# A change to a kernel

A Trainium2 kernel in raw Bass. Each change is traced through the code before it is run; then its result is given, and at the end why.

## The inputs

From the reference program:

~~~python
kernel_name = 'mk_conv_preact_d2_conv_nchw128_r4_5c31e9'
~~~

The reference program's inputs, by name, type and shape:

~~~text
x: float32 [4, 32, 64, 64]
L0_conv_conv_a_w: float32 [16, 32, 3, 3]
L0_conv_conv_a_b: float32 [16]
L0_conv_conv_b_w: float32 [16, 32, 3, 3]
L0_conv_conv_b_b: float32 [16]
L0_conv_bn_a_gamma: float32 [16]
L0_conv_bn_a_beta: float32 [16]
L0_conv_bn_a_mean: float32 [16]
L0_conv_bn_a_var: float32 [16]
L0_conv_bn_b_gamma: float32 [16]
L0_conv_bn_b_beta: float32 [16]
L0_conv_bn_b_mean: float32 [16]
L0_conv_bn_b_var: float32 [16]
L0_conv_att_a_w: float32 [1, 18, 1, 1]
L0_conv_att_a_b: float32 [1]
L0_conv_att_b_w: float32 [1, 18, 1, 1]
L0_conv_att_b_b: float32 [1]
L0_conv_att_bn_a_gamma: float32 [1]
L0_conv_att_bn_a_beta: float32 [1]
L0_conv_att_bn_a_mean: float32 [1]
L0_conv_att_bn_a_var: float32 [1]
L0_conv_att_bn_b_gamma: float32 [1]
L0_conv_att_bn_b_beta: float32 [1]
L0_conv_att_bn_b_mean: float32 [1]
L0_conv_att_bn_b_var: float32 [1]
L0_conv_attn_a_w: float32 [1, 4, 3, 3]
L0_conv_attn_b_w: float32 [1, 4, 3, 3]
L0_conv_scale1: float32 []
L0_conv_scale2: float32 []
L1_conv_offset_w: float32 [18, 32, 3, 3]
L1_conv_offset_b: float32 [18]
L1_conv_mod_w: float32 [9, 32, 3, 3]
L1_conv_mod_b: float32 [9]
L1_conv_weight: float32 [32, 32, 3, 3]
L1_conv_bias: float32 [32]
L1_conv_gamma: float32 [32]
L1_conv_beta: float32 [32]
~~~

## The kernel

This version passes the check below. Parts that the changes do not touch are left out, as marked.

~~~python
import concourse.bass as bass
from concourse import mybir
from contextlib import ExitStack
import numpy as np
B, C, H, W = 4, 32, 64, 64
NPIX = H * W
KK = 9
BR = C // 2
P128 = B * C
PAD_T = 2
XR, XC = H + 6, W + 2
AR = H + 2
CH_ROWS = 8
NCH = H // CH_ROWS
HH = H // 2
NQ = HH // CH_ROWS
NT = B * HH
NOFF = 27
NCOL = B * NOFF
NATT = B * 2
NPOS = 4
MAP_ROWS = 3 * C
NPART = 3
NXP = NPART * B
SELK = NXP * 2 + 2
KW = KK * C
G3 = 3 * C
GW = KK * G3
ZPIECE = 10
ZLEAD = 6
ZSLOTS = HH + ZLEAD
X_ENDS = (0, 2, 4, 6, 7, 8)
BR_EPS, ATT_EPS, GN_EPS, BN_EPS = 1e-3, 1e-5, 1e-5, 1e-5
BANK = 512
CREDIT = 4
V_CB, V_GAMMA, V_BETA, V_MEAN, V_VAR, V_ATTW, V_SCALE, V_DBIAS, V_DGAMMA, V_DBETA = range(10)
A_WGH, A_WGW, A_B, A_GAMMA, A_BETA, A_MEAN, A_VAR = range(7)
def conv_deform_kernel(nc, d, scratch, out):
    f32 = mybir.dt.float32
    bf16 = mybir.dt.bfloat16
    ALU = mybir.AluOpType
    ACT = mybir.ActivationFunctionType
    AX = mybir.AxisListType
    ds = bass.ds
    ctx = ExitStack()
    with ctx:
        def sb(name, shape, dt=f32):
            return ctx.enter_context(nc.sbuf_tensor(name, shape, dt))
        def sem(name):
            return ctx.enter_context(nc.semaphore(name))
        x_sb = sb("x_sb", [P128, NPIX])
        xpad = sb("xpad", [P128, XR, XC])
        wz = sb("wz", [P128, B, KW])
        vec = sb("vec", [P128, 10])
        attp = sb("attp", [MAP_ROWS, 7, 2])
        attt = sb("attt", [MAP_ROWS, 2, 3, 2])
        attu = sb("attu", [MAP_ROWS, 2, 3, 2])
        rowm = sb("rowm", [MAP_ROWS, 5])
        attm = sb("attm", [P128, MAP_ROWS])
        attw = sb("attw", [P128, MAP_ROWS])
        offb = sb("offb", [P128, NCOL])
        rbias = sb("rbias", [P128, 3])
        warm = sb("warm", [P128, 6])
        avg4 = sb("avg4", [P128, P128])
        identf = sb("identf", [P128, P128])
        identh = sb("identh", [P128, P128], bf16)
        sel = sb("sel", [SELK, B + 1, P128], bf16)
        small = sb("small", [P128, 64])
        stats = sb("stats", [P128, NCH, 6])
# ... lines 70 to 85 left out
        zreg = sb("zreg", [P128, ZSLOTS, KW])
        preg = sb("preg", [P128, KK * HH * W], bf16)
        areg = sb("areg", [P128, 2 * B * CH_ROWS * XC])
        wreg = sb("wreg", [P128, NPIX // 2])
        sreg = sb("sreg", [P128, 4 * 3 * 2 * W + KK * NCOL])
        w0 = wreg[0:3 * C, 0:3 * C].rearrange("p (x o) -> p x o", x=3)
        def xrep_of(flat):
            return flat[0:3 * C, :].rearrange("p (b n) -> p b n", b=B)
        REP = B * CH_ROWS * XC
        free_p = preg[:, 2 * NPIX:2 * NPIX + 4 * REP].bitcast(f32)
        xrep = [xrep_of(v) for v in (
            hx[:, :, :, :].rearrange("p a k x -> p (a k x)")[:, 0:REP],
            prod[:, :, :].rearrange("p a n -> p (a n)")[:, 0:REP],
            offs[:, :, :].rearrange("p y n -> p (y n)")[:, 0:REP],
            hy[:, :, :].rearrange("p n r -> p (n r)")[:, 0:REP],
            areg[:, 0:REP], areg[:, REP:2 * REP],
            free_p[:, 0:REP], free_p[:, REP:2 * REP])]
        blkm = wreg[0:MAP_ROWS, KK * P128:(KK + 2) * P128].rearrange("p (s m) -> p s m", s=2)
        mapw = wreg[0:MAP_ROWS, (KK + 2) * P128:(KK + 5) * P128].rearrange("p (x m) -> p x m", x=3)
        tpart = wreg[:, :].bitcast(bf16)
        far_x = wreg[:, 0:6 * P128].rearrange("p (i k m) -> p i k m", i=2, k=3)
        far_z = wreg[:, 6 * P128:6 * P128 + 2 * KW].rearrange("p (i k o) -> p k i o", i=2, k=KK)
        far_p = wreg[:, 6 * P128 + 2 * KW:6 * P128 + 4 * KW].rearrange("p (k i o) -> p k i o", k=KK, i=2)
        stage = sreg[:, 0:12 * P128].rearrange("p (s x n) -> p s x n", s=4, x=3)
        woff = sreg[:, 12 * P128:12 * P128 + KK * NCOL].rearrange("p (k n) -> p k n", k=KK)
        xs_sb = sreg[:, 0:ZSLOTS * P128 // 2].bitcast(bf16)
        z_sb = zreg
        zflat = zreg[:, :, :].rearrange("p a n -> p (a n)")
        attrep = zflat[0:MAP_ROWS, 0:AR * AR].rearrange("p (r x) -> p r x", x=AR)
        wz_rep = zflat[:, 2 * AR * AR:2 * AR * AR + KW]
        wz_rest = zflat[:, 2 * AR * AR + KW:2 * AR * AR + 2 * KW]
        wz_parts = zflat[:, 2 * AR * AR + 2 * KW:2 * AR * AR + 3 * KW + KW // 2].bitcast(bf16)\
            .rearrange("p (q n) -> p q n", q=3)
        xparts = zflat[:, ZSLOTS * KW - NPART * ZSLOTS * W:ZSLOTS * KW].bitcast(bf16)\
            .rearrange("p (q n) -> p q n", q=NPART)
        xrest = areg[:, 0:ZPIECE * P128]
        out_t = zflat[:, 0:NPIX]
        f_sb = preg[:, 0:2 * NPIX].bitcast(f32)
        px = preg[0:SELK, :].rearrange("p (k n) -> p k n", k=KK)
# ... lines 125 to 130 left out
        ps = ctx.enter_context(nc.psum_tensor("ps", [P128, 8 * BANK], f32))
        x_loaded = [sem(f"x_loaded{i}") for i in range(len(X_ENDS) - 1)]
        xrep_ready = [sem(f"xrep_ready{c}") for c in range(NCH)]
        xrep_last = [sem(f"xrep_last{c}") for c in range(NCH)]
        zeroed = sem("zeroed")
        w0_loaded = sem("w0_loaded")
        params_loaded = sem("params_loaded")
        map_loaded = sem("map_loaded")
        late_loaded = sem("late_loaded")
        vchain = sem("vchain")
        st_ready = sem("st_ready")
        pool_turns = sem("pool_turns")
        load_turns = sem("load_turns")
        pe_turns = sem("pe_turns")
        warmed = sem("warmed")
        warm_in = sem("warm_in")
        root_in = sem("root_in")
        root_done = sem("root_done")
        x1_ready = sem("x1_ready")
        rbias_ready = sem("rbias_ready")
        xpad_zeroed = sem("xpad_zeroed")
        attpad_zeroed = sem("attpad_zeroed")
        norm1 = sem("norm1")
        bn0_ready = sem("bn0_ready")
        attw_ready = sem("attw_ready")
        mapw_ready = sem("mapw_ready")
        conv_ready = sem("conv_ready")
        f_ready = sem("f_ready")
        att_ready = sem("att_ready")
        att_saved = sem("att_saved")
        pos_loaded = sem("pos_loaded")
        att_shifted = sem("att_shifted")
        map_ready = sem("map_ready")
# ... lines 164 to 220 left out
        def per_tile(ap):
            return ap.rearrange("p (y b k) -> p y b k", y=HH, b=B)
        HALF = W // 2
        ZH = KW // 2
        def dist_ps(bank):
            return ps[:, bank * BANK:(bank + 2) * BANK].rearrange("p (h n) -> p h n", h=2)[:, :, 0:KK * HALF]
        def zt_ps(bank):
            return ps[:, bank * BANK:(bank + 2) * BANK].rearrange("p (h n) -> p h n", h=2)\
                [:, :, KK * HALF:KK * HALF + ZH]
        PAIR_BANKS = (0, 6)
        TAPS = (range(0, BANK // G3), range(BANK // G3, KK))
        def g_ps(u, h):
            at = (2 + 2 * u + h) * BANK
            return ps[:, at:at + len(TAPS[h]) * G3].rearrange("p (k r o) -> p k r o", r=3, o=C)
# ... lines 235 to 237 left out
        def z_ps(u, bank=6):
            return ps[:, (bank + u) * BANK:(bank + u) * BANK + KW]
        LEAD_BANKS = (6, 6, 2, 2, 6, 6)
        def pair(row):
            return xpad[:, ds(row, 2, step=HH), :]
        def col(i, n=P128):
            return small[0:n, i:i + 1]
        MV, RSTD, BS, BB, MV2, RSTD2, MVB, SQ, MEANB, DB, SC, SH, T0, T1 = \
            0, 2, 3, 4, 5, 7, 8, 10, 11, 12, 14, 15, 16, 17
        ROOT_IN, ROOT_OUT, ROOT_TMP = 40, 44, 48
        PX_DMAS = 2 * KK
        NLATE = 2 * B + 5
        NREP = C * 3
        REPLEN = CH_ROWS * XC
        LOADS = [(q * CH_ROWS + (ZLEAD if q else 0), (q + 1) * CH_ROWS + ZLEAD) for q in range(NQ)]
        PIECES = [(q * ZPIECE, min((q + 1) * ZPIECE, ZSLOTS)) for q in range(NQ)]
        FIRST = 5
        NORM1 = NCH // 2 + 1
        block = ctx.enter_context(nc.Block())
        def replicate(eng, c, b):
            for dy in range(3):
                r = c * CH_ROWS + PAD_T - 1 + dy
                eng.dma_start(xrep[c][dy * C:(dy + 1) * C, b, :],
                              xpad[b * C:(b + 1) * C, r:r + CH_ROWS, :].rearrange("c r x -> c (r x)"))\
                    .then_inc((xrep_last if b == B - 1 else xrep_ready)[c], 16)
        FAR = H + 2
        FAR1 = 128
        def far_rows(eng, tile, turn):
            tiles, turns, code = (eng.alloc_register(n) for n in ("far_tiles", "far_turn", "far_code"))
            eng.reg_mov(tiles, 0)
            eng.reg_mov(turns, 0)
            eng.reg_load(code, next_far[0:1, 0:1])
            with eng.While(lambda: eng.snap(code, min_val=0, max_val=NT * FAR1) < NT * FAR1):
# ... lines 271 to 273 left out
                y, b = eng.snap(t // B, min_val=0, max_val=HH - 1), eng.snap(t % B, min_val=0, max_val=B - 1)
                tile(b, y, eng.snap(tiles, min_val=0, max_val=NT))
                eng.reg_add(tiles, tiles, 1)
                with eng.Fori(1, reach_t + 1) as e:
# ... lines 278 to 281 left out
        def _(sync):
            for i, (c0, c1) in enumerate(zip(X_ENDS[:-1], X_ENDS[1:])):
                sync.dma_start(x_sb[:, c0 * BANK:c1 * BANK], d["x"][:, c0 * BANK:c1 * BANK])\
                    .then_inc(x_loaded[i], 16)
            for dy in range(3):
                sync.dma_start(w0[dy * C:(dy + 1) * C, :, :], d["w0"][:, 3 * dy:3 * dy + 3, :])\
                    .then_inc(w0_loaded, 16)
            for i in range(4):
                sync.dma_start(wz_rep[i * C:(i + 1) * C, :], d["wz"]).then_inc(wz_loaded, 16)
            sync.wait_ge(zeroed, 2)
            sync.wait_ge(attpad_zeroed, 1)
            for dy in range(3):
                at = dy * C + NATT
                sync.dma_start(zflat[at:at + NPOS, 0:AR * AR], d["pos"][dy]).then_inc(pos_loaded, 16)
            for b in range(B):
                s = slice(b * C, (b + 1) * C)
                sync.dma_start(woff[s, :, b * NOFF:(b + 1) * NOFF], d["woff"]).then_inc(late_loaded, 16)
            for c in range(NCH):
                sync.wait_ge(norm1, (c + 1) // 2 + 1)
                replicate(sync, c, 0)
                replicate(sync, c, 1)
            for b in range(B):
                s = slice(b * C, (b + 1) * C)
                sync.dma_start(wz[s, b, :], d["wz"]).then_inc(late_loaded, 16)
            sync.dma_start(offb[:, :], d["offb"]).then_inc(late_loaded, 16)
            sync.dma_start(avg4[:, :], d["avg4"]).then_inc(late_loaded, 16)
            sync.dma_start(identf[:, :], d["identf"]).then_inc(late_loaded, 16)
            sync.dma_start(identh[:, :], d["identh"].bitcast(bf16)).then_inc(late_loaded, 16)
            sync.dma_start(sel[:, :, :], d["sel"].bitcast(bf16)).then_inc(late_loaded, 16)
            sync.wait_ge(sig_used, NCH + CREDIT)
            sync.dma_start(px[SELK - 2:SELK, :, :], d["prow"].bitcast(bf16)).then_inc(px_ready, 16)
            def store_parts(q):
                sync.wait_ge(xparts_ready, 2 * (q + 1))
                for b in range(B):
                    sync.dma_start(scratch.rearrange("(b q c) f -> b c q f", b=B, q=NPART)
                                   [b, :, :, PIECES[q][0] * P128:PIECES[q][1] * P128],
                                   xparts[b * C:(b + 1) * C, :, PIECES[q][0] * P128:PIECES[q][1] * P128])\
                        .then_inc(xparts_stored, 16)
            def load_piece(b, q):
                f0, f1 = LOADS[q][0] * P128, LOADS[q][1] * P128
                rows = scratch.rearrange("(b r) f -> b r f", b=B)[ds(b, 1), :, f0:f1]\
                    .rearrange("b r f -> (b r) f")
                sync.dma_start(xs_sb[0:NPART * C, f0:f1], rows).then_inc(xs_loaded, 16)
                sync.dma_start(xs_sb[NPART * C:P128, f0:f1], rows[0:C, :]).then_inc(xs_loaded, 16)
            def regroup_offsets(q):
                n = CH_ROWS * W
                sync.wait_ge(px_ready, 16 * (1 + q * PX_DMAS))
                sync.wait_ge(tp_saved, q + 1 + CREDIT)
                for g in range(2):
                    for k in range(KK):
                        sync.dma_start(px[g * NXP:(g + 1) * NXP, k, q * n:(q + 1) * n],
                                       tpart[k * NXP:(k + 1) * NXP,
                                             g * HH * W + q * n:g * HH * W + (q + 1) * n])\
                            .then_inc(px_ready, 16)
# ... lines 336 to 359 left out
                sync.dma_start(out[:, c * BANK:(c + 1) * BANK], x_sb[:, c * BANK:(c + 1) * BANK])\
                    .then_inc(stored, 16)
            sync.wait_ge(stored, 16 * NCH)
        @block.gpsimd
        def _(pool):
            pool.memset(xpad[:, :, :], 0.0).then_inc(xpad_zeroed, 1)
            pool.memset(attrep, 0.0).then_inc(attpad_zeroed, 1)
            pool.memset(woff[:, :, :], 0.0).then_inc(zeroed, 1)
            pool.memset(wz[:, :, :], 0.0).then_inc(zeroed, 1)
            for c in range(NCH):
                pool.wait_ge(norm1, (c + 1) // 2 + 1)
                replicate(pool, c, 3)
            def stage_row(slot, row):
                for dx in range(3):
                    pool.tensor_copy(stage[:, slot, dx, :].rearrange("p (g x) -> p g x", g=2),
                                     pair(row)[:, :, dx:dx + W]).then_inc(row_staged, 1)
            pool.wait_ge(norm2, 2)
            for row in (2, 3, 4):
                pool.wait_ge(off_ready, row - 2 + CREDIT)
                stage_row(row % 4, row + PAD_T)
            pool.wait_ge(norm2, 4)
            with pool.Fori(1, HH // 4) as iy:
                y = iy * 4
                for u in range(4):
                    pool.wait_ge(off_ready, y + (u - 1 + CREDIT))
                    pool.sem_inc(pool_turns, 1)
                    stage_row((u + 1) % 4, y + (u + 1 + PAD_T))
            far_row = pool.alloc_register("far_row")
            def far_stage(b, y, row, n):
                pool.wait_ge(far_zmade, n + CREDIT)
                pool.sem_inc(pool_turns, 1)
                for i in range(2):
                    for ky in range(3):
                        for g in range(2):
                            at = y + (g * HH + ky - 1 + PAD_T) + (row * -1 if i else row)
                            pool.reg_alu(far_row, at + FAR, FAR + PAD_T - 1, ALU.max)
                            pool.reg_alu(far_row, far_row, FAR + PAD_T + H, ALU.min)
                            pool.reg_alu(far_row, far_row, FAR, ALU.subtract)
                            r = pool.snap(far_row, min_val=PAD_T - 1, max_val=PAD_T + H)
                            copy = pool.tensor_copy(far_x[:, i, ky, g * W:(g + 1) * W],
                                                    xpad[:, ds(r, 1), 1:1 + W]
                                                    .rearrange("p a x -> p (a x)"))
                copy.then_inc(far_staged, 1)
            pool.wait_ge(reach_ready, 2)
            pool.wait_ge(px_ready, 16 * (1 + NQ * PX_DMAS))
            far_rows(pool, lambda b, y, n: None, far_stage)
        @block.tensor
        def _(pe):
            pe.wait_ge(w0_loaded, 16 * 3)
            def conv_chunk(c, u):
                pe.wait_ge(xrep_ready[c], 16 * 3 * (B - 1))
                pe.wait_ge(xrep_last[c], 16 * 3)
                rows = xrep[c].rearrange("p b (r x) -> p b r x", x=XC)
                for dx in range(3):
                    for b in range(B):
                        mm = pe.matmul(ps[b * C:(b + 1) * C, u * BANK:(u + 1) * BANK], w0[:, dx, :],
                                       rows[:, b, :, dx:dx + W], start=dx == 0, stop=dx == 2,
                                       tile_position=(0, b * C))
                mm.then_inc(conv_ready, 1)
            def att_chunk(c, u):
                pe.wait_ge(f_ready, c + (1 + CREDIT))
                pe.wait_ge(att_saved, 2 * c + (CREDIT - 2))
                if c >= 2:
                    pe.wait_ge(att_shifted, c - 1)
                pe.matmul(ps[0:MAP_ROWS, (2 + u) * BANK:(3 + u) * BANK], attw[:, :],
                          f_sb[:, ds(c * BANK, BANK)], start=True, stop=True).then_inc(att_ready, 1)
            def map_chunk(c, u):
                last = min(c + 2, NCH)
                pe.wait_ge(att_saved, 2 * last + CREDIT)
                pe.wait_ge(att_shifted, last)
                pe.wait_ge(sig_ready, c + (CREDIT - 1))
                for dx in range(3):
                    mm = pe.matmul(ps[:, (4 + u) * BANK:(5 + u) * BANK], mapw[:, dx, :],
                                   attrep[:, c * CH_ROWS + 1:(c + 1) * CH_ROWS + 1, dx:dx + W],
                                   start=dx == 0, stop=dx == 2)
                mm.then_inc(map_ready, 1)
            conv_chunk(0, 0)
            pe.wait_ge(attw_ready, 1)
            for c in range(NCH - 1):
# ... lines 439 to 441 left out
                if c == 2:
                    pe.wait_ge(mapw_ready, 1)
                    pe.wait_ge(pos_loaded, 16 * 3)
                if c >= 2:
                    map_chunk(c - 2, c % 2)
# ... lines 447 to 449 left out
            def keep_clock(n):
                for _ in range(n):
                    pe.matmul(ps[:, 7 * BANK:8 * BANK], mapw[:, 0, :],
                              attrep[:, 0:CH_ROWS, 0:W], start=True, stop=True)
            pe.wait_ge(late_loaded, 16 * NLATE)
            def distance(b, y, bank=0):
                w = sel[:, ds(b, 1), :].rearrange("p a n -> p (a n)")
                for h in range(2):
                    mm = pe.matmul(dist_ps(bank)[:, h, :], w, px[:, :, ds(y * W + h * HALF, HALF)],
                                   start=True, stop=True)
                mm.then_inc(dist_made, 1)
            def conv_quarter(q, between=None):
                for u in range(CH_ROWS):
                    if between and u == 4:
# ... lines 464 to 466 left out
                    for t in range(KK):
                        if t == 2 * KK // 3:
                            if isinstance(rows, int) and rows == 0:
                                pe.wait_ge(second_staged, 3)
                            else:
                                pe.wait_ge(row_staged, rows)
                        mm = pe.matmul(ps[:, (u % 4) * BANK:(u % 4) * BANK + NCOL],
                                       stage[:, (u + t // 3 - 1) % 4, t % 3, :],
                                       woff[:, t, :], start=t == 0, stop=t == KK - 1)
                    mm.then_inc(off_ready, 1)
            def parts_quarter(q):
                pe.wait_ge(parts_ready, q + 1)
                pe.wait_ge(tp_saved, q + CREDIT)
                for i in range(CH_ROWS):
                    mm = pe.transpose(tp_ps[:, i * P128:(i + 1) * P128],
                                      parts[:, ds(q * CH_ROWS + i, 1), :, :, :]
                                      .rearrange("p y k q b -> p (y k q b)"), identh[:, :])
                mm.then_inc(tp_ready, 1)
# ... lines 485 to 494 left out
            def second():
                pe.wait_ge(dist_ready, 2)
                distance(0, 1, 6)
            conv_quarter(NQ - 1, second)
            parts_quarter(NQ - 2)
            def keep_clock_short(n):
                for _ in range(n):
                    pe.matmul(ps[:, 5 * BANK:6 * BANK], identh[0:SELK, :], px[:, 0, 0:BANK],
                              start=True, stop=True)
            keep_clock_short(2)
            pe.wait_ge(reach_in, NQ)
            pe.wait_ge(dist_ready, 3)
            pe.transpose(ps[:, 6 * BANK:6 * BANK + P128], reach[:, :], identf[:, :]).then_inc(reach_t, 1)
            keep_clock_short(5)
            parts_quarter(NQ - 1)
# ... lines 510 to 513 left out
            def z_row(n, u, bank=6):
                for i in range(2):
                    mm = pe.matmul(z_ps(u, bank), xs_sb[:, ds(n * P128, P128)], wzp[:, i, :],
                                   start=i == 0, stop=i == 1)
                return mm
            pe.wait_ge(wzp_ready, 4)
            keep_clock_short(3)
            def sample(out, w, z):
                def tap(g, k):
                    s = slice(g * W, (g + 1) * W)
                    return pe.matmul(out(k)[s], w[s, k, :], z(k)[s], start=True, stop=True,
                                     tile_position=(g * W, g * W))
# ... lines 526 to 566 left out
                        def out(k, u=u):
                            h = k // len(TAPS[0])
                            return g_ps(u, h)[:, k - TAPS[h][0], :, :]
# ... lines 570 to 572 left out
            def far_tile(b, y, n):
                pe.wait_ge(dist_ready, n + (NT + 3))
                distance(b, y)
            def far_turn(b, y, row, n):
                pe.wait_ge(far_staged, n + 1)
                for i in range(2):
# ... lines 579 to 586 left out
                def out(k):
                    h = k // len(TAPS[0])
                    return far_ps[h][:, k - TAPS[h][0], :, :]
# ... lines 590 to 596 left out
            for c in range(NCH):
                if c >= 4:
                    pe.wait_ge(outt_saved, c - 3)
                for i in range(4):
                    mm = pe.transpose(ps[:, (c % 4) * BANK + i * P128:(c % 4) * BANK + (i + 1) * P128],
                                      acc[:, 4 * c + i, :, :].rearrange("p b o -> p (b o)"), identf[:, :])
                mm.then_inc(outt_made, 1)
            pe.wait_ge(bst_ready, 1)
            pe.matmul(ps[:, 4 * BANK:4 * BANK + 1], avg4[:, :], col(MVB), start=True, stop=True)\
                .then_inc(bmean_ready, 1)
            pe.wait_ge(bvar_in, 1)
            pe.matmul(ps[:, 5 * BANK:5 * BANK + 1], avg4[:, :], col(SQ), start=True, stop=True)\
                .then_inc(bvar_ready, 1)
        @block.scalar
        def _(act):
            act.wait_ge(warm_in, 1)
            act.activation(warm[:, 1:2], warm[:, 0:1], ACT.Sqrt).then_inc(warmed, 1)
            act.dma_start(vec[:, :], d["vec"]).then_inc(params_loaded, 16)
            act.dma_start(attm[:, :], d["attm"]).then_inc(params_loaded, 16)
            act.dma_start(attp[:, :, :], d["attp"]).then_inc(map_loaded, 16)
            act.dma_start(attt[:, :, :], d["attt"]).then_inc(map_loaded, 16)
            act.dma_start(rowm[:, :], d["rowm"]).then_inc(map_loaded, 16)
            act.dma_start(blkm[:, :, :], d["blkm"]).then_inc(map_loaded, 16)
            act.dma_start(tile_code[:, :], d["tcode"]).then_inc(map_loaded, 16)
            def root(i, n=P128, w=1):
                act.wait_ge(root_in, i + 1)
                act.activation(small[0:n, ROOT_OUT:ROOT_OUT + w], small[0:n, ROOT_IN:ROOT_IN + w],
                               ACT.Sqrt).then_inc(root_done, 1)
            root(0)
            for c in range(NCH // 2):
                act.wait_ge(norm1, (c + 1) // 2 + 1)
                replicate(act, c, 2)
            root(1)
            root(2, MAP_ROWS, 2)
            act.activation(warm[:, 2:3], warm[:, 0:1], ACT.Sigmoid).then_inc(warmed, 1)
            act.wait_ge(bn0_ready, 1)
            def save_branches(c, u):
                act.wait_ge(conv_ready, c + 1)
                act.activation(f_sb[:, ds(c * BANK, BANK)], ps[:, u * BANK:(u + 1) * BANK],
                               ACT.Identity, bias=col(BB), scale=col(BS)).then_inc(f_ready, 1)
            def sigmoid_map(c, u):
                act.wait_ge(map_ready, c + 1)
                act.wait_ge(sig_used, c + (CREDIT - 1))
                act.activation(sig[:, u, :], ps[:, (4 + u) * BANK:(5 + u) * BANK], ACT.Sigmoid)\
                    .then_inc(sig_ready, 1)
            def shift_att(c, u):
                act.wait_ge(att_ready, c + 1)
                act.activation(attrep[2 * C:2 * C + NATT, c * CH_ROWS:(c + 1) * CH_ROWS, 1:1 + W],
                               ps[2 * C:2 * C + NATT, (2 + u) * BANK:(3 + u) * BANK]
                               .rearrange("p (r x) -> p r x", x=W), ACT.Copy).then_inc(att_shifted, 1)
            act.wait_ge(attpad_zeroed, 1)
            for c in range(NCH):
                if c < NCH // 2:
# ... lines 650 to 663 left out
            for dx in range(3):
                act.activation(stage[:, 1, dx, :].rearrange("p (g x) -> p g x", g=2),
                               pair(PAD_T + 1)[:, :, dx:dx + W], ACT.Copy).then_inc(second_staged, 1)
            act.wait_ge(rbias_ready, 3)
            def distance(t, bank=0):
                act.activation(hx[:, t % 4, :, :].rearrange("p k (h x) -> p h k x", h=2),
                               dist_ps(bank).rearrange("p h (k x) -> p h k x", k=KK), ACT.Abs)\
                    .then_inc(dist_ready, 1)
            def weights(t):
                act.activation(dist[:, t % 4, :], dist[:, t % 4, :],
                               ACT.Relu, bias=rbias[:, 0:1], scale=-1.0).then_inc(hx_ready, 1)
            def offsets(q):
                rows = ds(q * CH_ROWS, CH_ROWS)
                act.wait_ge(off_saved, q * CH_ROWS + (CH_ROWS + CREDIT))
                act.activation(mod_v[:, rows], mod_v[:, rows], ACT.Sigmoid).then_inc(mod_ready, 1)
                for r in range(3):
                    act.activation(per_tile(hy[:, :, r])[:, rows], oy_v[:, rows], ACT.Abs,
                                   bias=rbias[:, r:r + 1]).then_inc(hya_ready, 1)
            def save_parts(q):
                rows = ds(q * CH_ROWS, CH_ROWS)
                act.wait_ge(tp_ready, q + 1)
                dst = tpart[0:NPART * B * KK, :].rearrange("p (g y x) -> p g y x", g=2, x=W)
                act.activation(dst[:, :, rows, :], tp_ps.rearrange("p (y g x) -> p g y x", y=CH_ROWS, g=2),
                               ACT.Copy).then_inc(tp_saved, 1)
# ... lines 688 to 723 left out
            def far_tile(b, y, n):
                act.wait_ge(dist_made, n + (NT + 3))
                act.wait_ge(hx_ready, n + (NT + 3))
                distance(0)
                act.wait_ge(dist_ready, n + (NT + 4))
                weights(0)
            def far_turn(b, y, row, n):
                act.wait_ge(far_zmade, n + (1 + CREDIT))
                for i in range(2):
                    save = act.activation(far_z[:, :, i, :],
                                          z_ps(i).rearrange("p (k o) -> p k o", k=KK), ACT.Copy)
                save.then_inc(far_zsaved, 1)
# ... lines 736 to 738 left out
            for c in range(NCH):
                act.wait_ge(outt_made, c + 1)
                dst = out_t.rearrange("p (g y x) -> p g y x", g=2, x=W)
                act.activation(dst[:, :, 4 * c:4 * c + 4, :],
                               ps[:, (c % 4) * BANK:(c % 4 + 1) * BANK]
                               .rearrange("p (y g x) -> p g y x", y=4, g=2),
                               ACT.Identity, bias=vec[:, V_DBIAS:V_DBIAS + 1]).then_inc(outt_saved, 1)
            root(4)
            act.wait_ge(bnc_ready, 1)
            for c in range(NCH):
# ... lines 749 to 751 left out
        def _(vector):
            links = 0
            roots = 0
            def chain(ins):
                nonlocal links
                links += 1
                ins.then_inc(vchain, 1)
                vector.wait_ge(vchain, links)
            def rstd(dst, var, eps):
                nonlocal roots
                n, w = dst.shape
                v, r, t = (small[0:n, i:i + w] for i in (ROOT_IN, ROOT_OUT, ROOT_TMP))
                vector.tensor_scalar(v, var, eps, None, ALU.add).then_inc(root_in, 1)
                roots += 1
                vector.wait_ge(root_done, roots)
                chain(vector.reciprocal(dst, r))
                chain(vector.tensor_tensor(t, dst, dst, ALU.mult))
                chain(vector.scalar_tensor_tensor(t, t, -0.5, v, ALU.mult, ALU.mult))
                chain(vector.scalar_tensor_tensor(dst, t, 1.5, dst, ALU.add, ALU.mult))
            vector.memset(warm[:, :], 1.0).then_inc(warm_in, 1)
            for s_ in (far_zmade, far_used, f_ready, att_saved, sig_ready, sig_used, off_ready, off_saved, tp_saved,
                       zrow_saved, g_used):
                vector.sem_inc(s_, CREDIT)
            for s_, n in ((dist_ready, 1), (hx_ready, 1), (zrow_made, 2), (g_ready, 3)):
                vector.sem_inc(s_, n)
            for r in range(3):
                vector.memset(rbias[:, r:r + 1], 1.0 - r).then_inc(rbias_ready, 1)
            for c in range(NCH):
                if c in X_ENDS:
# ... lines 781 to 783 left out
            chain(vector.bn_aggr(small[:, MV:MV + 2], stats[:, :, :]))
            rstd(col(RSTD), col(MV + 1), GN_EPS)
            vector.wait_ge(xpad_zeroed, 1)
            inner = xpad[:, PAD_T:PAD_T + H, 1:1 + W]
            x3 = x_sb[:, :].rearrange("p (y x) -> p y x", y=H)
            ends = [0] + [min((2 * i + 1) * CH_ROWS + 1, H) for i in range(NORM1)]
            for r0, r1 in zip(ends[:-1], ends[1:]):
                vector.tensor_scalar(inner[:, r0:r1, :], x3[:, r0:r1, :], col(MV), col(RSTD),
                                     ALU.subtract, ALU.mult).then_inc(norm1, 1)
            vector.wait_ge(params_loaded, 32)
            p_ = lambda i: vec[:, i:i + 1]
            rstd(col(BS), p_(V_VAR), BR_EPS)
            chain(vector.tensor_tensor(col(BS), col(BS), p_(V_GAMMA), ALU.mult))
            chain(vector.tensor_tensor(col(BB), p_(V_CB), p_(V_MEAN), ALU.subtract))
            vector.scalar_tensor_tensor(col(BB), col(BB), col(BS), p_(V_BETA), ALU.mult, ALU.add)\
                .then_inc(bn0_ready, 1)
            vector.tensor_scalar(attw[:, :], attm[:, :], p_(V_ATTW), None, ALU.mult)\
                .then_inc(attw_ready, 1)
            vector.wait_ge(map_loaded, 80)
            R = MAP_ROWS
            a_ = lambda i: attp[:, i, :]
            t0, t1 = small[0:R, T0:T0 + 2], small[0:R, T1:T1 + 2]
            s_att, u_ = small[0:R, 21:23], small[0:R, 23:25]
            M_ATT, M_GH, M_GW, M_PR, M_ONE = (rowm[:, i:i + 1] for i in range(5))
            rstd(s_att, a_(A_VAR), ATT_EPS)
            chain(vector.tensor_tensor(s_att, s_att, a_(A_GAMMA), ALU.mult))
            chain(vector.tensor_tensor(t0, a_(A_B), a_(A_MEAN), ALU.subtract))
            chain(vector.tensor_scalar(u_, t0, M_ONE, M_ATT, ALU.mult, ALU.add))
            chain(vector.scalar_tensor_tensor(u_, a_(A_WGH), M_GH, u_, ALU.mult, ALU.add))
            chain(vector.scalar_tensor_tensor(u_, a_(A_WGW), M_GW, u_, ALU.mult, ALU.add))
            chain(vector.tensor_tensor(u_, u_, s_att, ALU.mult))
            chain(vector.scalar_tensor_tensor(u_, a_(A_BETA), M_ONE, u_, ALU.mult, ALU.add))
            wide = u_.unsqueeze(1).to_broadcast([R, 3, 2])
            u3, t3 = attu[:, 0], attu[:, 1]
            chain(vector.tensor_tensor(u3, wide, attt[:, 0], ALU.mult))
            chain(vector.tensor_scalar(t3, attt[:, 1], M_GH, None, ALU.mult))
            chain(vector.scalar_tensor_tensor(t3, attt[:, 1], M_GW, t3, ALU.mult, ALU.add))
            chain(vector.scalar_tensor_tensor(t3, attt[:, 1], M_PR, t3, ALU.mult, ALU.add))
            chain(vector.tensor_tensor(u3, u3, t3, ALU.add))
            for dx in range(3):
                weight = vector.tensor_scalar(mapw[:, dx, :], blkm[:, 0, :], attu[:, 0, dx, 0:1], None, ALU.mult)
            chain(weight)
            for dx in range(3):
                weight = vector.scalar_tensor_tensor(mapw[:, dx, :], blkm[:, 1, :], attu[:, 0, dx, 1:2],
                                                     mapw[:, dx, :], ALU.mult, ALU.add)
            weight.then_inc(mapw_ready, 1)
            vector.wait_ge(wz_loaded, 16 * 4)
# ... lines 831 to 836 left out
            for i, group, part in ((0, slice(0, 3 * C), 0), (0, slice(3 * C, 4 * C), 1),
                                   (1, slice(0, C), 2), (1, slice(C, 2 * C), 1)):
                vector.tensor_copy(wzp[group, i, :], wz_parts[group, part, :]).then_inc(wzp_ready, 1)
            vector.wait_ge(attpad_zeroed, 1)
            def save_att(c, u):
                vector.wait_ge(att_ready, c + 1)
                for dy in range(2):
                    r = c * CH_ROWS + 2 - dy
                    vector.tensor_copy(attrep[dy * C:dy * C + NATT, r:r + CH_ROWS, 1:1 + W],
                                       ps[dy * C:dy * C + NATT, (2 + u) * BANK:(3 + u) * BANK]
                                       .rearrange("p (r x) -> p r x", x=W)).then_inc(att_saved, 1)
            def add_branches(c):
                u, x_c = c % 2, x_sb[:, c * BANK:(c + 1) * BANK]
                vector.wait_ge(sig_ready, c + 1 + CREDIT)
                if c >= 2:
                    vector.wait_ge(x1_ready, c - 1)
                vector.scalar_tensor_tensor(prod[:, u, 0:BANK], sig[:, u, :], p_(V_SCALE),
                                            f_sb[:, c * BANK:(c + 1) * BANK],
                                            ALU.mult, ALU.mult).then_inc(sig_used, 1)
                if c > 0:
                    statistics(c - 1)
                vector.wait_ge(sig_used, c + 1 + CREDIT)
                vector.tensor_tensor(x_c, prod[:, u, 0:BANK], x_c, ALU.add).then_inc(x1_ready, 1)
            def statistics(c):
                vector.wait_ge(x1_ready, c + 1)
                vector.bn_stats(stats[:, c, :], x_sb[:, c * BANK:(c + 1) * BANK]).then_inc(st_ready, 1)
# ... lines 863 to 873 left out
            for i, (r0, r1) in enumerate(pieces2):
                vector.tensor_scalar(inner[:, r0:r1, :], x3[:, r0:r1, :], col(MV2),
                                     col(RSTD2), ALU.subtract, ALU.mult).then_inc(norm2, 1)
                if i == 1:
                    vector.wait_ge(norm2, 2)
                    for slot, row in ((3, PAD_T - 1), (0, PAD_T)):
                        for dx in range(3):
                            vector.tensor_copy(stage[:, slot, dx, :].rearrange("p (g x) -> p g x", g=2),
                                               pair(row)[:, :, dx:dx + W]).then_inc(first_staged, 1)
            vector.wait_ge(late_loaded, 16 * NLATE)
            links_q = 6
            def link(ins, q, n):
                ins.then_inc(quarter_link, 1)
                vector.wait_ge(quarter_link, q * links_q + (n + 1))
# ... lines 888 to 925 left out
            def vertical_weights(q):
                rows = ds(q * CH_ROWS, CH_ROWS)
                vector.wait_ge(mod_ready, q + 1)
                for r in range(3):
                    hyr = per_tile(hy[:, :, r])[:, rows]
                    vector.wait_ge(hya_ready, q * 3 + (r + 1))
                    link(vector.tensor_scalar(hyr, hyr, -1.0, 0.0, ALU.add, ALU.min), q, 3 + r)
                    vector.scalar_tensor_tensor(hyr, hyr, -2.0, mod_v[:, rows], ALU.mult, ALU.mult)\
                        .then_inc(hy_ready, 1)
# ... lines 935 to 944 left out
            vector.wait_ge(reach_row, 1)
            vector.tensor_copy(reach_i[:, :], ps[0:1, 7 * BANK:7 * BANK + P128]).then_inc(reach_read, 1)
            vertical_weights(NQ - 1)
            vector.wait_ge(reach_read, 1)
# ... lines 949 to 975 left out
            def add_up(t):
                b, y = t // HH, t % HH
                vector.wait_ge(g_used, t + 1 + CREDIT)
                here = acc[:, y, b, :].rearrange("p (a e) -> p a e", e=2)
                vector.tensor_reduce(here, prod[:, t % 3, :].rearrange("p (a n e) -> p a e n", a=C // 2, e=2),
                                     AX.X, ALU.add).then_inc(acc_ready, 1)
# ... lines 982 to 986 left out
            def far_tile(b, y, n):
                vector.memset(far_r[:, :], 1.0).then_inc(far_turns, 1)
            def far_turn(b, y, row, n):
                oy = offs[:, ds(y, 1), ds(b * NOFF, KK)].rearrange("p a k -> p (a k)")
                mod = offs[:, ds(y, 1), ds(b * NOFF + 2 * KK, KK)].rearrange("p a k -> p (a k)")
# ... lines 992 to 1050 left out
def _lay_out(i):
# ... lines 1052 to 1055 left out
    def bf(v):
        return (np.ascontiguousarray(v, f).view(np.uint32) >> 16).astype(np.uint16)
    d = {"x": a["x"].reshape(P128, NPIX)}
    taps = lambda w: np.ascontiguousarray(w.reshape(w.shape[0], w.shape[1], KK))
    both = lambda n: np.concatenate([L0(n.replace("?", "a")), L0(n.replace("?", "b"))])
    d["w0"] = taps(both("conv_?_w")).transpose(1, 2, 0)
    cols = [both("conv_?_b"), both("bn_?_gamma"), both("bn_?_beta"), both("bn_?_mean"),
            both("bn_?_var"),
            np.concatenate([L0("att_a_w")[0, :BR, 0, 0], L0("att_b_w")[0, :BR, 0, 0]]),
            np.concatenate([np.broadcast_to(L0("scale1"), (BR,)), np.broadcast_to(L0("scale2"), (BR,))]),
            L1("bias"), L1("gamma"), L1("beta")]
    d["vec"] = np.tile(np.stack(cols, 1), (B, 1))
    ow, ob = L1("offset_w"), L1("offset_b")
    d["woff"] = taps(np.concatenate([ow[0::2], ow[1::2], L1("mod_w")])).transpose(1, 2, 0)
    d["offb"] = np.tile(np.concatenate([ob[0::2], ob[1::2], L1("mod_b")]), (P128, B))
    d["wz"] = taps(L1("weight")).transpose(1, 2, 0).reshape(C, KW)
    per = [[L0(f"att_{s}_w")[0, BR, 0, 0], L0(f"att_{s}_w")[0, BR + 1, 0, 0], L0(f"att_{s}_b")[0],
            L0(f"att_bn_{s}_gamma")[0], L0(f"att_bn_{s}_beta")[0], L0(f"att_bn_{s}_mean")[0],
            L0(f"att_bn_{s}_var")[0]] for s in "ab"]
    d["attp"] = np.tile(np.array(per, f).T[None], (MAP_ROWS, 1, 1))
    row, shift = np.arange(MAP_ROWS) % C, np.arange(MAP_ROWS) // C
    kind = np.where(row < NATT, 0, np.where(row < NATT + NPOS, row - NATT + 1, 5))
    chan = np.array([0, 1, 2, 3, 0, 0])[kind]
    attn = np.stack([taps(L0("attn_a_w"))[0], taps(L0("attn_b_w"))[0]])
    d["attt"] = np.stack([np.stack([attn[:, 0, 3 * shift + dx], attn[:, chan, 3 * shift + dx]])
                          for dx in range(3)]).transpose(3, 1, 0, 2)
    d["rowm"] = (kind[:, None] == np.arange(5)).astype(f)
    p = np.arange(P128)
    pb, pbr = p // C, (p % C) // BR
    rb = np.where(row < NATT, row // 2, np.where(row < NATT + NPOS, -1, -2))
    rbr = row % 2
    m = np.stack([(pbr == s)[None] & ((rb[:, None] == -1) | ((rb[:, None] == pb) & (rbr[:, None] == s)))
                  for s in range(2)], 1)
    d["blkm"] = m.astype(f)
    d["attm"] = ((row[None] < NATT) & (row[None] // 2 == pb[:, None]) & (row[None] % 2 == pbr[:, None])).astype(f)
    gh = np.abs(np.arange(H, dtype=f) - H // 2 + f(0.5)) / f(H // 2)
    gw = np.abs(np.arange(W, dtype=f) - W // 2 + f(0.5)) / f(W // 2)
    GHt, GWt = np.broadcast_to(gh[:, None], (H, W)), np.broadcast_to(gw[None], (H, W))
    pr = np.sqrt(GHt ** 2 + GWt ** 2)
    k = f(2.0) / (pr.max() - pr.min())
    pr = k * pr + (f(1.0) - pr.max() * k)
    pos = np.zeros((4, AR, AR), f)
    pos[:, 1:1 + H, 1:1 + W] = np.stack([GHt, GWt, pr, np.ones((H, W), f)])
    tall = np.concatenate([np.zeros((4, 1, AR), f), pos, np.zeros((4, 1, AR), f)], 1)
    d["pos"] = np.stack([tall[:, dy:dy + AR] for dy in range(3)]).reshape(3, NPOS, AR * AR)
    d["avg4"] = ((p[:, None] % C) == (p[None] % C)).astype(f) / f(B)
    d["tcode"] = (128 * (np.arange(NT, dtype=f) - NT))[None]
    d["identf"] = np.eye(P128, dtype=f)
    d["identh"] = bf(np.eye(P128))
    sel = np.zeros((SELK, B + 1, P128), f)
    for b in range(B):
        for part in range(NPART):
            for g in range(2):
                sel[g * NXP + part * B + b, b, g * W:(g + 1) * W] = 1
        sel[SELK - 2, b] = 1
        sel[SELK - 1, b] = -(p % W)
    d["sel"] = bf(sel)
    xk = np.arange(W)[None] + (np.arange(KK) % 3 - 1)[:, None]
    prow = np.ones((2, KK, HH, W), f)
    prow[0] = xk[:, None, :]
    d["prow"] = bf(prow.reshape(2, KK, HH * W))
    return {n: np.ascontiguousarray(v) for n, v in d.items()}
def kernel(**inputs):
# ... lines 1119 to 1123 left out
    for name, v in data.items():
        arrays[f"in_{name}"] = v
        aps[name] = nc.dram_tensor(f"in_{name}", v.shape, mybir.dt.from_np(v.dtype),
                                   kind="ExternalInput").ap()
    out = nc.dram_tensor("out", (P128, NPIX), mybir.dt.float32, kind="ExternalOutput").ap()
    scratch = nc.dram_tensor("scratch", (B * NPART * C, ZSLOTS * P128), mybir.dt.bfloat16).ap()
# ... lines 1130 to 1133 left out
~~~

## The check

Each version is built for the chip and then run in the instruction-level simulator with its race detector on. The run must end, and the outputs must be finite and agree with the reference within bounds. A version can fail by a data race, a semaphore race, a deadlock, NaN or inf, wrong values, a read of memory that it has not written, or a refusal by the build. The simulator fills memory that was never written with NaN and refuses most reads of bytes that still belong to an earlier tile.

## Change 1, to the kernel above

~~~diff
--- before.py
+++ after.py
@@ -17,9 +17,13 @@
 NT = B * HH
 NOFF = 27
 NCOL = B * NOFF
+ATT_ROWS = KK * B * 2
+POS_ROWS = KK * 4
+MAP_ROWS = ATT_ROWS + POS_ROWS
+IMLEN = H * AR
 NATT = B * 2
 NPOS = 4
-MAP_ROWS = 3 * C
+GRP_ROWS = 3 * C
 NPART = 3
 NXP = NPART * B
 SELK = NXP * 2 + 2
@@ -52,12 +56,12 @@
         xpad = sb("xpad", [P128, XR, XC])
         wz = sb("wz", [P128, B, KW])
         vec = sb("vec", [P128, 10])
-        attp = sb("attp", [MAP_ROWS, 7, 2])
-        attt = sb("attt", [MAP_ROWS, 2, 3, 2])
-        attu = sb("attu", [MAP_ROWS, 2, 3, 2])
-        rowm = sb("rowm", [MAP_ROWS, 5])
-        attm = sb("attm", [P128, MAP_ROWS])
-        attw = sb("attw", [P128, MAP_ROWS])
+        attp = sb("attp", [GRP_ROWS, 7, 2])
+        attt = sb("attt", [GRP_ROWS, 2, 3, 2])
+        attu = sb("attu", [GRP_ROWS, 2, 3, 2])
+        rowm = sb("rowm", [GRP_ROWS, 5])
+        attm = sb("attm", [P128, GRP_ROWS])
+        attw = sb("attw", [P128, GRP_ROWS])
         offb = sb("offb", [P128, NCOL])
         rbias = sb("rbias", [P128, 3])
         warm = sb("warm", [P128, 6])
@@ -100,8 +104,8 @@
             hy[:, :, :].rearrange("p n r -> p (n r)")[:, 0:REP],
             areg[:, 0:REP], areg[:, REP:2 * REP],
             free_p[:, 0:REP], free_p[:, REP:2 * REP])]
-        blkm = wreg[0:MAP_ROWS, KK * P128:(KK + 2) * P128].rearrange("p (s m) -> p s m", s=2)
-        mapw = wreg[0:MAP_ROWS, (KK + 2) * P128:(KK + 5) * P128].rearrange("p (x m) -> p x m", x=3)
+        blkm = wreg[0:GRP_ROWS, KK * P128:(KK + 2) * P128].rearrange("p (s m) -> p s m", s=2)
+        mapw = wreg[0:GRP_ROWS, (KK + 2) * P128:(KK + 5) * P128].rearrange("p (x m) -> p x m", x=3)
         tpart = wreg[:, :].bitcast(bf16)
         far_x = wreg[:, 0:6 * P128].rearrange("p (i k m) -> p i k m", i=2, k=3)
         far_z = wreg[:, 6 * P128:6 * P128 + 2 * KW].rearrange("p (i k o) -> p k i o", i=2, k=KK)
@@ -111,7 +115,7 @@
         xs_sb = sreg[:, 0:ZSLOTS * P128 // 2].bitcast(bf16)
         z_sb = zreg
         zflat = zreg[:, :, :].rearrange("p a n -> p (a n)")
-        attrep = zflat[0:MAP_ROWS, 0:AR * AR].rearrange("p (r x) -> p r x", x=AR)
+        attrep = zflat[0:GRP_ROWS, 0:AR * AR].rearrange("p (r x) -> p r x", x=AR)
         wz_rep = zflat[:, 2 * AR * AR:2 * AR * AR + KW]
         wz_rest = zflat[:, 2 * AR * AR + KW:2 * AR * AR + 2 * KW]
         wz_parts = zflat[:, 2 * AR * AR + 2 * KW:2 * AR * AR + 3 * KW + KW // 2].bitcast(bf16)\
@@ -149,6 +153,7 @@
         x1_ready = sem("x1_ready")
         rbias_ready = sem("rbias_ready")
         xpad_zeroed = sem("xpad_zeroed")
+        tables_zeroed = sem("tables_zeroed")
         attpad_zeroed = sem("attpad_zeroed")
         norm1 = sem("norm1")
         bn0_ready = sem("bn0_ready")
@@ -288,20 +293,20 @@
                     .then_inc(w0_loaded, 16)
             for i in range(4):
                 sync.dma_start(wz_rep[i * C:(i + 1) * C, :], d["wz"]).then_inc(wz_loaded, 16)
-            sync.wait_ge(zeroed, 2)
-            sync.wait_ge(attpad_zeroed, 1)
+            sync.wait_ge(tables_zeroed, 4)
             for dy in range(3):
-                at = dy * C + NATT
-                sync.dma_start(zflat[at:at + NPOS, 0:AR * AR], d["pos"][dy]).then_inc(pos_loaded, 16)
-            for b in range(B):
-                s = slice(b * C, (b + 1) * C)
-                sync.dma_start(woff[s, :, b * NOFF:(b + 1) * NOFF], d["woff"]).then_inc(late_loaded, 16)
+                for at, n, t0 in ((0, NATT, 0), (NATT, NPOS, ATT_ROWS)):
+                    rows = slice(dy * C + at, dy * C + at + n)
+                    sync.dma_start(rowm[rows, :], d["rowm"][t0:t0 + n, :]).then_inc(map_loaded, 16)
+                    sync.dma_start(blkm[rows, :, :], d["blkm"][t0:t0 + n, :, :]).then_inc(map_loaded, 16)
             for c in range(NCH):
                 sync.wait_ge(norm1, (c + 1) // 2 + 1)
                 replicate(sync, c, 0)
                 replicate(sync, c, 1)
+            sync.wait_ge(zeroed, 2)
             for b in range(B):
                 s = slice(b * C, (b + 1) * C)
+                sync.dma_start(woff[s, :, b * NOFF:(b + 1) * NOFF], d["woff"]).then_inc(late_loaded, 16)
                 sync.dma_start(wz[s, b, :], d["wz"]).then_inc(late_loaded, 16)
             sync.dma_start(offb[:, :], d["offb"]).then_inc(late_loaded, 16)
             sync.dma_start(avg4[:, :], d["avg4"]).then_inc(late_loaded, 16)
@@ -366,6 +371,11 @@
             pool.memset(attrep, 0.0).then_inc(attpad_zeroed, 1)
             pool.memset(woff[:, :, :], 0.0).then_inc(zeroed, 1)
             pool.memset(wz[:, :, :], 0.0).then_inc(zeroed, 1)
+            pool.wait_ge(attpad_zeroed, 1)
+            for dy in range(3):
+                at = dy * C + NATT
+                pool.dma_start(attrep[at:at + NPOS, 1:1 + H, :].rearrange("p r x -> p (r x)"),
+                               d["pos"][3 * dy * NPOS:(3 * dy + 1) * NPOS, :]).then_inc(pos_loaded, 16)
             for c in range(NCH):
                 pool.wait_ge(norm1, (c + 1) // 2 + 1)
                 replicate(pool, c, 3)
@@ -421,7 +431,7 @@
                 pe.wait_ge(att_saved, 2 * c + (CREDIT - 2))
                 if c >= 2:
                     pe.wait_ge(att_shifted, c - 1)
-                pe.matmul(ps[0:MAP_ROWS, (2 + u) * BANK:(3 + u) * BANK], attw[:, :],
+                pe.matmul(ps[0:GRP_ROWS, (2 + u) * BANK:(3 + u) * BANK], attw[:, :],
                           f_sb[:, ds(c * BANK, BANK)], start=True, stop=True).then_inc(att_ready, 1)
             def map_chunk(c, u):
                 last = min(c + 2, NCH)
@@ -612,11 +622,16 @@
             act.wait_ge(warm_in, 1)
             act.activation(warm[:, 1:2], warm[:, 0:1], ACT.Sqrt).then_inc(warmed, 1)
             act.dma_start(vec[:, :], d["vec"]).then_inc(params_loaded, 16)
-            act.dma_start(attm[:, :], d["attm"]).then_inc(params_loaded, 16)
-            act.dma_start(attp[:, :, :], d["attp"]).then_inc(map_loaded, 16)
-            act.dma_start(attt[:, :, :], d["attt"]).then_inc(map_loaded, 16)
-            act.dma_start(rowm[:, :], d["rowm"]).then_inc(map_loaded, 16)
-            act.dma_start(blkm[:, :, :], d["blkm"]).then_inc(map_loaded, 16)
+            act.dma_start(attp[:, :, :], d["attp"][0:GRP_ROWS]).then_inc(map_loaded, 16)
+            act.wait_ge(tables_zeroed, 4)
+            for dy in range(3):
+                act.dma_start(attm[:, dy * C:dy * C + NATT], d["attm"]).then_inc(params_loaded, 16)
+            for dy in range(3):
+                for at, n, t0 in ((0, NATT, 0), (NATT, NPOS, ATT_ROWS)):
+                    rows = slice(dy * C + at, dy * C + at + n)
+                    for dx in range(3):
+                        t = t0 + (3 * dy + dx) * n
+                        act.dma_start(attt[rows, :, dx, :], d["attt"][t:t + n, :, :]).then_inc(map_loaded, 16)
             act.dma_start(tile_code[:, :], d["tcode"]).then_inc(map_loaded, 16)
             def root(i, n=P128, w=1):
                 act.wait_ge(root_in, i + 1)
@@ -627,7 +642,7 @@
                 act.wait_ge(norm1, (c + 1) // 2 + 1)
                 replicate(act, c, 2)
             root(1)
-            root(2, MAP_ROWS, 2)
+            root(2, GRP_ROWS, 2)
             act.activation(warm[:, 2:3], warm[:, 0:1], ACT.Sigmoid).then_inc(warmed, 1)
             act.wait_ge(bn0_ready, 1)
             def save_branches(c, u):
@@ -768,6 +783,10 @@
                 chain(vector.tensor_tensor(t, dst, dst, ALU.mult))
                 chain(vector.scalar_tensor_tensor(t, t, -0.5, v, ALU.mult, ALU.mult))
                 chain(vector.scalar_tensor_tensor(dst, t, 1.5, dst, ALU.add, ALU.mult))
+            vector.memset(rowm[:, :], 0.0).then_inc(tables_zeroed, 1)
+            vector.memset(attt[:, :, :, :], 0.0).then_inc(tables_zeroed, 1)
+            vector.memset(attm[:, :], 0.0).then_inc(tables_zeroed, 1)
+            vector.memset(blkm[:, :, :], 0.0).then_inc(tables_zeroed, 1)
             vector.memset(warm[:, :], 1.0).then_inc(warm_in, 1)
             for s_ in (far_zmade, far_used, f_ready, att_saved, sig_ready, sig_used, off_ready, off_saved, tp_saved,
                        zrow_saved, g_used):
@@ -790,7 +809,7 @@
             for r0, r1 in zip(ends[:-1], ends[1:]):
                 vector.tensor_scalar(inner[:, r0:r1, :], x3[:, r0:r1, :], col(MV), col(RSTD),
                                      ALU.subtract, ALU.mult).then_inc(norm1, 1)
-            vector.wait_ge(params_loaded, 32)
+            vector.wait_ge(params_loaded, 16 * 4)
             p_ = lambda i: vec[:, i:i + 1]
             rstd(col(BS), p_(V_VAR), BR_EPS)
             chain(vector.tensor_tensor(col(BS), col(BS), p_(V_GAMMA), ALU.mult))
@@ -799,8 +818,8 @@
                 .then_inc(bn0_ready, 1)
             vector.tensor_scalar(attw[:, :], attm[:, :], p_(V_ATTW), None, ALU.mult)\
                 .then_inc(attw_ready, 1)
-            vector.wait_ge(map_loaded, 80)
-            R = MAP_ROWS
+            vector.wait_ge(map_loaded, 16 * 32)
+            R = GRP_ROWS
             a_ = lambda i: attp[:, i, :]
             t0, t1 = small[0:R, T0:T0 + 2], small[0:R, T1:T1 + 2]
             s_att, u_ = small[0:R, 21:23], small[0:R, 23:25]
@@ -1073,21 +1092,21 @@
             L0(f"att_bn_{s}_gamma")[0], L0(f"att_bn_{s}_beta")[0], L0(f"att_bn_{s}_mean")[0],
             L0(f"att_bn_{s}_var")[0]] for s in "ab"]
     d["attp"] = np.tile(np.array(per, f).T[None], (MAP_ROWS, 1, 1))
-    row, shift = np.arange(MAP_ROWS) % C, np.arange(MAP_ROWS) // C
-    kind = np.where(row < NATT, 0, np.where(row < NATT + NPOS, row - NATT + 1, 5))
-    chan = np.array([0, 1, 2, 3, 0, 0])[kind]
+    tap = np.concatenate([np.repeat(np.arange(KK), B * 2), np.repeat(np.arange(KK), 4)])
+    chan = np.concatenate([np.zeros(ATT_ROWS, int), np.tile([1, 2, 3, 0], KK)])
     attn = np.stack([taps(L0("attn_a_w"))[0], taps(L0("attn_b_w"))[0]])
-    d["attt"] = np.stack([np.stack([attn[:, 0, 3 * shift + dx], attn[:, chan, 3 * shift + dx]])
-                          for dx in range(3)]).transpose(3, 1, 0, 2)
+    d["attt"] = np.stack([attn[:, 0, tap], attn[:, chan, tap]]).transpose(2, 0, 1)
+    kind = np.concatenate([np.zeros(ATT_ROWS, int), np.tile([1, 2, 3, 4], KK)])
     d["rowm"] = (kind[:, None] == np.arange(5)).astype(f)
     p = np.arange(P128)
     pb, pbr = p // C, (p % C) // BR
-    rb = np.where(row < NATT, row // 2, np.where(row < NATT + NPOS, -1, -2))
-    rbr = row % 2
+    rb = np.concatenate([np.tile(np.repeat(np.arange(B), 2), KK), np.full(POS_ROWS, -1)])
+    rbr = np.concatenate([np.tile([0, 1], KK * B), np.full(POS_ROWS, -1)])
     m = np.stack([(pbr == s)[None] & ((rb[:, None] == -1) | ((rb[:, None] == pb) & (rbr[:, None] == s)))
                   for s in range(2)], 1)
     d["blkm"] = m.astype(f)
-    d["attm"] = ((row[None] < NATT) & (row[None] // 2 == pb[:, None]) & (row[None] % 2 == pbr[:, None])).astype(f)
+    q = np.arange(B * 2)
+    d["attm"] = ((q[None] // 2 == pb[:, None]) & (q[None] % 2 == pbr[:, None])).astype(f)
     gh = np.abs(np.arange(H, dtype=f) - H // 2 + f(0.5)) / f(H // 2)
     gw = np.abs(np.arange(W, dtype=f) - W // 2 + f(0.5)) / f(W // 2)
     GHt, GWt = np.broadcast_to(gh[:, None], (H, W)), np.broadcast_to(gw[None], (H, W))
@@ -1096,8 +1115,8 @@
     pr = k * pr + (f(1.0) - pr.max() * k)
     pos = np.zeros((4, AR, AR), f)
     pos[:, 1:1 + H, 1:1 + W] = np.stack([GHt, GWt, pr, np.ones((H, W), f)])
-    tall = np.concatenate([np.zeros((4, 1, AR), f), pos, np.zeros((4, 1, AR), f)], 1)
-    d["pos"] = np.stack([tall[:, dy:dy + AR] for dy in range(3)]).reshape(3, NPOS, AR * AR)
+    flat = np.concatenate([pos.reshape(4, AR * AR), np.zeros((4, 2 * AR), f)], 1)
+    d["pos"] = np.concatenate([flat[:, (t // 3) * AR + t % 3:][:, :IMLEN] for t in range(KK)])
     d["avg4"] = ((p[:, None] % C) == (p[None] % C)).astype(f) / f(B)
     d["tcode"] = (128 * (np.arange(NT, dtype=f) - NT))[None]
     d["identf"] = np.eye(P128, dtype=f)
~~~

### Trace

**Step 1. The hunks in order.**
- Constants: `MAP_ROWS` becomes 72 + 36 = 108; the old meaning, 3 * 32 = 96, moves to `GRP_ROWS`; `IMLEN` = 64 * 66 = 4224.
- Tiles `attp`, `attt`, `attu`, `rowm`, `attm`, `attw`, and views `blkm`, `mapw`, `attrep`, are sized by `GRP_ROWS`, so stay at 96.
- New semaphore `tables_zeroed`.
- sync: waits `tables_zeroed` 4, loads `rowm` and `blkm` by groups, no longer loads `pos`; the `zeroed` wait and the `woff` loads move behind `replicate`.
- gpsimd: waits `attpad_zeroed`, then issues the three `pos` loads.
- tensor: output of `att_chunk` renamed to 96 rows.
- scalar: `attp` sliced, a `tables_zeroed` wait, three `attm` loads, eighteen `attt` loads; `root(2, GRP_ROWS, 2)`.
- vector: four memsets at the front; waits become 64 and 512; `R = GRP_ROWS`.
- `_lay_out`: new shapes for `attt`, `rowm`, `blkm`, `attm`, `pos`.

**Step 2. Shapes of the tables.** `tap` has 9 * 8 + 9 * 4 = 108 entries. `attn[:, 0, tap]` is (2, 108); the stack is (2, 2, 108) as (which, branch, row), and the transpose gives (108, 2, 2). The load writes `attt[rows, :, dx, :]`, shape (n, 2, 2) as (which, branch), from `d["attt"][t:t + n, :, :]`. The axes agree.

Row index: `t = t0 + (3 * dy + dx) * n`. For dy=0, dx=0 attention rows: t=0..7, tap 0. For dy=1, dx=2: t=40..47, tap 5. For the last position group, dy=2, dx=2: t = 72 + 32 = 104..107, tap 8. The old table used `3 * shift + dx`, with shift = row // 32 = dy, so the tap is the same. The position channels are `[1, 2, 3, 0]`; the old `chan[kind]` for kinds 1..4 gave 1, 2, 3, 0. These match.

**Step 3. `rowm`, `blkm`, `attm`.** `d["rowm"][0:8]` has kind 0, and `[72:76]` has kinds 1..4, the old order. `d["blkm"]` is (108, 2, 128); rows 0..7 have rb = 0,0,1,1,2,2,3,3 and rbr = 0,1,..., the old row // 2 and row % 2. Rows 72..75 have rb = -1 and pass every column of branch s, as before. `d["attm"]` is (128, 8), put at columns 0, 32 and 64 of a zeroed 96-column tile, which equals the old mask over `row < NATT`.

Do the 20 filler rows of each group stay harmless? Formerly they were masked by kind 5 and rb = -2; now `rowm`, `attt`, `attm` and `blkm` are memset to zero there. `attp` covers all 96 rows by `d["attp"][0:GRP_ROWS]`, so the reciprocal root in `rstd(s_att, a_(A_VAR), ATT_EPS)` has written, positive input. `mapw` on filler rows is 0.

**Step 4. `pos`.** `flat` holds 4356 + 132 = 4488 values; the largest slice starts at 2 * 66 + 2 = 134 and ends at 4358, so no slice is short. The array is (36, 4224). The load takes rows 12*dy to 12*dy + 4: tap 3*dy, offset dy * 66, hence image row j is pos[dy + j]. Destination row is 1 + j, 64 rows of 66, 4224 contiguous values inside the partition. Formerly attrep row r held tall[dy + r] = pos[dy + r - 1]; r = 1 + j gives pos[dy + j]. Same.

Rows 0 and 65 stay zero from the memset. `map_chunk` reads rows c*8+1 to c*8+8, thus 1..8 at c=0 and 57..64 at c=7, so never those two rows. Values agree.

**Step 5. Order of the `pos` loads.** Could the load meet the memset, since gpsimd's issue order is no completion order? `pool.wait_ge(attpad_zeroed, 1)` sits in front of the loads and is incremented by `pool.memset(attrep, 0.0)`. PE keeps `pe.wait_ge(pos_loaded, 16 * 3)`, and 3 loads give 48. Through that wait PE is also behind the memset of the filler partitions. `save_att` and `shift_att` write partitions dy*32..dy*32+7 while the loads write dy*32+8..+11: disjoint. A DMA may start at partition 8, 40 or 72, since the compute engines' quadrant matters are not involved.

**Step 6. `tables_zeroed`.** Four vector memsets each add 1, and both waiters ask for 4, the total; no smaller set meets it. The memsets wait on nothing, so neither sync nor scalar can block on them. Scalar first waits `warm_in`, whose memset follows the four in the vector stream and is also free. No cycle arises: vector reaches `root_in` without needing scalar's table loads, and scalar reaches `root(0)` after issuing them.

Every load into a zeroed tile lies behind such a wait: sync for `rowm` and `blkm`, scalar for `attm` and `attt`. `attp` and `vec` are not memset, so their earlier issue is sound. `blkm` occupies wreg columns 1152..1407; `w0` occupies 0..95, so the unordered `w0` load does not touch it.

**Step 7. Counts.** `params_loaded`: `vec` 1 + `attm` 3 = 4, and the wait is 64. `map_loaded`: `attp` 1, `attt` 3 * 2 * 3 = 18, `tile_code` 1, and on sync 3 * 2 * 2 = 12; total 32, wait 512. Both demand the full sum. The Trainium skill's page on DMA warns that a shared semaphore with several transfers in flight can reach a partial count early; waiting for the total is free of that. Vector's own zeroed filler cells are then behind the loads, which were behind the memsets, so the vector read after write is closed also.

**Step 8. `woff` moved.** `sync.wait_ge(zeroed, 2)` needs both the `woff` and `wz` memsets; they come on gpsimd before its `norm1` waits. `late_loaded` gets 4 + 4 + 5 = 13 = `NLATE`, unchanged. The PE waits it before the offset convolution. `stage` is sreg columns 0..1535 and `woff` starts at 1536, so late `woff` loads miss the first staged rows. `attpad_zeroed` was dropped on sync, yet sync no longer writes `attrep`.

**Step 9. Legality and leftovers.** `memset` on 96 partitions from partition 0 is ordinary. The tiny DMAs have equal shapes on both sides with a contiguous last dim of 2, 5, 8 or 128 values. In `_lay_out`, `row` and `shift` are gone, and no printed line uses them later; `tap` does not hide `taps`. Whether an unseen line names `MAP_ROWS` or waits `map_loaded` cannot be told.

**Step 10. Weighing.** No printed line yields a fault. The riskiest new access is the group loads into memset tables, closed by the two `wait_ge(tables_zeroed, 4)` lines and the 64 and 512 waits. The forecast is a pass.

Verdict before the run: it passes the check (chance of passing: 92 in 100).

### Result

The version passed the check. It also gave the right result on a Trainium2 chip.

## Why change 1 passed

A near version failed with a data race:

~~~text
RaceCondition: Single-core race (core 0)
WRITE(zreg) without proper synchronization with prior op WRITE(zreg) which is Pool instruction #6, but this WRITE is only synchronized with Pool instructions through #4. The current op is SDMA packets on SWDGE queue 0 (qPoolDynamic) engines 0,1,2,3 (#0 on engine 0).
Prior Instruction I-348 :  PL Memset out=[dt.float32@zreg_set:[[10944, 96], [1, 4356]]] mode=Const constant=0  update:S[attpad_zeroed]++1
[cut]
~~~

From that version to this one:

~~~diff
--- before.py
+++ after.py
@@ -372,4 +372,5 @@
             pool.memset(woff[:, :, :], 0.0).then_inc(zeroed, 1)
             pool.memset(wz[:, :, :], 0.0).then_inc(zeroed, 1)
+            pool.wait_ge(attpad_zeroed, 1)
             for dy in range(3):
                 at = dy * C + NATT
~~~

The riskiest place is the move of the three `pos` loads to gpsimd. They write `attrep[at:at + NPOS, 1:1 + H, :]`, which `pool.memset(attrep, 0.0)` zeroes on the same queue. Earlier code issued them from sync behind `sync.wait_ge(attpad_zeroed, 1)`; that wait went away with the loads. In the new place `pool.wait_ge(attpad_zeroed, 1)` stands before the loop, and the memset's completion increments that semaphore.

The near version lacks exactly that line. Its message names both sides: the prior write is the memset of `zreg`, 96 partitions by 4356, updating `attpad_zeroed`; the current one is SDMA packets on `qPoolDynamic`, engines 0 to 3. The pair is most likely the first `pos` load, whose four partitions fit four engines. The write is known ordered only through Pool instruction #4, while the memset is #6.

The rule comes from the message, and the Trainium skill's GPSIMD page agrees: completion gates what waits on the instruction's semaphore, and does not hold back the next Pool instruction. So queue order alone does not put the load's bytes after the zeros.

The other new memset-then-load pairs are held by `wait_ge(tables_zeroed, 4)`, and the counts 64 and 512 are full sums.

The trace in hindsight. Step 5 decided it: it asked whether gpsimd's issue order suffices and closed it with `pool.wait_ge(attpad_zeroed, 1)`, the line the near version lacks. Recounted: `map_loaded` 1 + 18 + 1 + 12 = 32; `params_loaded` 4; `late_loaded` 13; `pos` slices end at 4358 of 4488; `blkm` columns 1152 to 1407. Step 10 ranked the table loads above the `pos` loads; the shown failure was at the latter, though step 5 had closed it. Step 9 left unseen uses of `MAP_ROWS` and `map_loaded` open; the check and the chip run show that none broke these runs. What happens on a chip without the wait is not run.

To carry over. When DMA loads move onto the engine queue that zeroes their destination, check that a wait that proves the memset complete, or an explicit drain, stands before the first load, since sharing the queue does not order the two writes.
